# A change to a kernel

A Trainium2 kernel in raw Bass for eight cores. Each change is traced through the code before it is run; then its result is given, and at the end why.

## The inputs

From the reference program:

~~~python
kernel_name = 'mk_sandwich_d1_jaxref_2048_7a04d7'
def setup_inputs(seed: int = 0):
    np.random.seed(seed)
    _w = jnp.asarray
    def _L0_attn_setup():
        import jax, jax.numpy as jnp
        import numpy as np
        import math
        D_MODEL = 2048
        NUM_HEADS = 16
        D_K = D_MODEL // NUM_HEADS
        SEQ_LEN = 2048
        THETA = 10000.0
        BATCH = 2
        def _rope(t):
            S = t.shape[-2]
            dk = t.shape[-1]
            inv_freq = jnp.exp(-math.log(THETA) * jnp.arange(0, dk, 2, dtype=jnp.float32) / dk)
            pos = jnp.arange(S, dtype=jnp.float32)
            freqs = pos[:, None] * inv_freq[None, :]
            cos = jnp.cos(freqs)
            sin = jnp.sin(freqs)
            t1 = t[..., ::2]
            t2 = t[..., 1::2]
            rot = jnp.stack([t1 * cos - t2 * sin, t1 * sin + t2 * cos], axis=-1)
            return rot.reshape(t.shape)
        key = jax.random.key(seed)
        ks = jax.random.split(key, 5)
        std = (2.0 / (D_MODEL + D_MODEL)) ** 0.5
        return {'x': jax.random.normal(ks[0], (BATCH, SEQ_LEN, D_MODEL), dtype=jnp.float32), 'Wq': jax.random.normal(ks[1], (D_MODEL, D_MODEL), dtype=jnp.float32) * std, 'Wk': jax.random.normal(ks[2], (D_MODEL, D_MODEL), dtype=jnp.float32) * std, 'Wv': jax.random.normal(ks[3], (D_MODEL, D_MODEL), dtype=jnp.float32) * std, 'Wo': jax.random.normal(ks[4], (D_MODEL, D_MODEL), dtype=jnp.float32) * std}
    _L0_attn_in = _L0_attn_setup()
    def _L0_ffn_setup():
        import jax, jax.numpy as jnp
        import numpy as np
        HIDDEN = 2048
        INTER = 5632
        B, S = (2, 2048)
        def _ternary(key, shape):
            return jax.random.randint(key, shape, -1, 2).astype(jnp.float32)
        key = jax.random.key(seed)
        ks = jax.random.split(key, 7)
        x = jax.random.normal(ks[0], (B, S, HIDDEN), dtype=jnp.float32)
        gate_w = _ternary(ks[1], (INTER, HIDDEN))
        up_w = _ternary(ks[2], (INTER, HIDDEN))
        down_w = _ternary(ks[3], (HIDDEN, INTER))
        gate_s = jax.random.uniform(ks[4], (INTER,), minval=0.01, maxval=0.1, dtype=jnp.float32)
        up_s = jax.random.uniform(ks[5], (INTER,), minval=0.01, maxval=0.1, dtype=jnp.float32)
        down_s = jax.random.uniform(ks[6], (HIDDEN,), minval=0.01, maxval=0.1, dtype=jnp.float32)
        return {'x': x, 'gate_w': gate_w, 'up_w': up_w, 'down_w': down_w, 'gate_s': gate_s, 'up_s': up_s, 'down_s': down_s}
    _L0_ffn_in = _L0_ffn_setup()
    _d = {
        "L0_attn_x": _L0_attn_in["x"],
        "L0_attn_Wq": _L0_attn_in["Wq"],
        "L0_attn_Wk": _L0_attn_in["Wk"],
        "L0_attn_Wv": _L0_attn_in["Wv"],
        "L0_attn_Wo": _L0_attn_in["Wo"],
        "L0_ffn_gate_w": _L0_ffn_in["gate_w"],
        "L0_ffn_up_w": _L0_ffn_in["up_w"],
        "L0_ffn_down_w": _L0_ffn_in["down_w"],
        "L0_ffn_gate_s": _L0_ffn_in["gate_s"],
        "L0_ffn_up_s": _L0_ffn_in["up_s"],
        "L0_ffn_down_s": _L0_ffn_in["down_s"],
    }
    _x0 = _d["L0_attn_x"]
    _d["L0_attn_x"] = jax.random.normal(jax.random.fold_in(jax.random.key(seed), 1), (2, 4096, 2048), dtype=_x0.dtype)
    del _x0
    return _d
~~~

## The kernel

This version passes the check below. Parts that the changes do not touch are left out, as marked.

~~~python
import math
from contextlib import ExitStack
import numpy as np
import ml_dtypes
import concourse.bass as bass
import concourse.mybir as mybir
from concourse.bass_utils import run_bass_kernel_spmd
F32 = mybir.dt.float32
BF16 = mybir.dt.bfloat16
AF = mybir.ActivationFunctionType
ALU = mybir.AluOpType
B, S, D, H, DK, I = 2, 4096, 2048, 16, 128, 5632
DC = D // 128
# ... lines 14 to 20 stand in the diff
KIB = 1024
def bcast_ap(t, nrep, ncols):
    return bass.AP(t, 0, [[ncols, 128], [0, nrep], [1, ncols]])
class Chain:
    def __init__(self, engine, sem):
        self.engine = engine
        self.sem = sem
        self.n = 0
    def step(self, instruction):
        instruction.then_inc(self.sem, 1)
        self.n += 1
        self.engine.wait_ge(self.sem, self.n)
def build_nc():
# ... lines 34 to 41 left out
    wd_h = nc.dram_tensor("wd", [4, NG, 128, 4, 512], F32, kind="ExternalInput").ap()
    gs_h = nc.dram_tensor("gs", [128, IB], F32, kind="ExternalInput").ap()
    us_h = nc.dram_tensor("us", [128, IB], F32, kind="ExternalInput").ap()
    ds_h = nc.dram_tensor("ds", [D], F32, kind="ExternalInput")
# ... lines 46 to 63 stand in the diff
        ident = e(nc.sbuf_tensor("ident_s", [128, 128], BF16))
# ... lines 65 to 71 stand in the diff
        wk_sb = at("wk_sb", [128, H, DC, 128], BF16, 0)
        xs = [at(f"xs{i}", [128, D], F32, 64 + 8 * i) for i in range(8)]
# ... lines 74 to 111 stand in the diff
        psC = e(nc.psum_tensor("psC", [128, 512], F32))
        psD = e(nc.psum_tensor("psD", [128, 512], F32))
        psE = e(nc.psum_tensor("psE", [128, 1024], F32))
# ... lines 115 to 120 stand in the diff
        xs_ld = [sem(f"xs_ld{i}") for i in range(8)]
        xt_ld = [sem(f"xt_ld{i}") for i in range(2)]
        vx_st = sem("vx_st")
# ... lines 124 to 126 left out
        x_tr = sem("x_tr")
        ln_cp = sem("ln_cp")
        lnq_st = sem("lnq_st")
        wk_ld = [sem(f"wk_ld{h}") for h in range(H)]
# ... lines 131 to 133 left out
        k_read = sem("k_read")
        k_rope = sem("k_rope")
        k_st = [sem(f"k_st{i}") for i in range(4)]
        v_mm = sem("v_mm")
        v_cp = sem("v_cp")
        v_st = [sem(f"v_st{i}") for i in range(4)]
        wq_ld = [sem(f"wq_ld{h}") for h in range(H)]
        lnq_ld = [sem(f"lnq_ld{i}") for i in range(2)]
        q_mm = sem("q_mm")
        q_read = sem("q_read")
        q_rope = sem("q_rope")
        mask_ld = sem("mask_ld")
        ksb_ld = [sem(f"ksb_ld{i}") for i in range(2)]
        vsb_ld = [sem(f"vsb_ld{i}") for i in range(2)]
        sc_mm = sem("sc_mm")
# ... lines 149 to 159 stand in the diff
        o_stat = sem("o_stat")
        o_var = sem("o_var")
# ... lines 162 to 176 left out
        dw_ld = [sem(f"dw_ld{g}") for g in range(NG)]
# ... lines 178 to 182 left out
        d_root = sem("d_root")
        d_scale = sem("d_scale")
# ... lines 185 to 193 stand in the diff
        STEPS += [("K", 0, 0), ("S", 0, 6), ("N", 0, 5), ("T", 0, 4),
                  ("K", 0, 1), ("S", 0, 7), ("N", 0, 6), ("T", 0, 5),
                  ("K", 0, 2), ("N", 0, 7), ("T", 0, 6), ("K", 0, 3), ("T", 0, 7)]
        STEPS += [("R", 0, h) for h in range(4)]
# ... lines 198 to 209 left out
        for s in range(2, 7):
            n_pairs = 12 if s == 2 else 16
            for i in range(n_pairs):
                STEPS += [("V", s, i + 16 - n_pairs), ("K", s, i), ("R", s, i)]
                if i < 12:
# ... lines 215 to 223 stand in the diff
        with nc.Block() as block:
            @block.sync
            def _(sp):
# ... lines 227 to 229 left out
                sp.dma_start(out=ident[:], in_=ident_h).then_inc(scales_ld, 16)
                sp.dma_start(out=mask_sb[:], in_=mask_h).then_inc(mask_ld, 16)
                for i in range(1, 8):
                    sp.dma_start(out=xs[i][:], in_=xk_h[i]).then_inc(xs_ld[i], 16)
                for i in range(2):
                    sp.dma_start(out=tab[i][:], in_=rope_h[i]).then_inc(tab_ld[i], 16)
                ku = vu = 0
                for kind, s, i in STEPS:
# ... lines 238 to 240 left out
                    if kind == "T" and i % 4 == 3:
                        sp.wait_ge(ln_cp, 2 * i + 2)
                        sp.dma_start(out=lnq_scr[i // 4], in_=qst[i // 4 == 1][:]).then_inc(lnq_st, 16)
                    if kind == "R":
                        sp.wait_ge(k_rope, ku + 1)
                        sp.dma_start(out=k_scr[i, :, s * 512:(s + 1) * 512], in_=kout[ku % 4][:]
                                     ).then_inc(k_st[ku % 4], 16)
# ... lines 248 to 253 stand in the diff
                            sp.wait_ge(lnq_st, 16 * 2)
                            for j in range(2):
                                sp.dma_start(out=xt[j][:], in_=xk_h[8 + j]).then_inc(xt_ld[j], 16)
# ... lines 257 to 264 stand in the diff
                            sp.wait_ge(x_norm, 32)
                            for nt in range(2):
                                sp.dma_start(out=lnq[nt][:], in_=lnq_scr[4 * nt:4 * nt + 4].rearrange(
# ... lines 268 to 286 stand in the diff
                for t in range(8):
                    sp.wait_ge(x2_sum, 4 * t + 4)
# ... lines 289 to 292 left out
                sp.wait_ge(hdn_done, 2 * IB)
                sp.dma_start(out=x2s[0][:], in_=x2_scr[0]).then_inc(x2s_ld[0], 16)
                sp.dma_start(out=x2s[1][:], in_=x2_scr[1]).then_inc(x2s_ld[1], 16)
                for t in range(8):
                    sp.wait_ge(fin, t + 1)
                    sp.dma_start(out=out_h[t], in_=x2s[t % 2][:]).then_inc(out_st[t % 2], 16)
                    if t + 2 < 8:
                        sp.wait_ge(out_st[t % 2], 16 * (t // 2 + 1))
                        sp.dma_start(out=x2s[t % 2][:], in_=x2_scr[t + 2]).then_inc(x2s_ld[t % 2], 16)
                sp.wait_ge(out_st[0], 16 * 4)
# ... lines 303 to 324 stand in the diff
                        pool.wait_ge(u_mm, done + 1)
                    pool.dma_start(out=gsb[ib % 3][:], in_=wg_h[ib]).then_inc(gu_ld[ib % 3], 16)
                    pool.dma_start(out=usb[ib % 3][:], in_=wu_h[ib]).then_inc(gu_ld[ib % 3], 16)
# ... lines 328 to 332 left out
                pool.wait_ge(hdn_done, 2 * IB)
                for g in range(8, NG):
                    pool.dma_start(out=dsb[g][:], in_=wd_h[0, g]).then_inc(dw_ld[g], 16)
                for c in range(1, 4):
                    for g in range(NG):
                        pool.wait_ge(d_group, 8 * (NG * (c - 1) + g + 1))
# ... lines 339 to 345 stand in the diff
                    if kind == "T":
                        pair = 4 if i < 8 and i % 2 == 1 else 6
                        before = i - 2 if i <= 8 else i - 1
                        pe.wait_ge(x_norm, i + 1)
                        for half in range(2):
                            if before >= 0:
                                pe.wait_ge(ln_cp, 2 * before + half + 1)
# ... lines 353 to 357 left out
                            tr.then_inc(x_tr, 1)
                    if kind == "K":
                        if s == 0:
                            pe.wait_ge(wk_ld[i], 16)
                        if i == 0:
                            pe.wait_ge(ln_cp, 8 * (s + 1))
                        if ku >= 4:
                            pe.wait_ge(k_read, ku - 3)
                        for dc in range(DC):
                            mm = pe.matmul(bank[ku % 4], wk_sb[:, i, dc, :], lnT[s % 2][:, dc, :],
                                           start=dc == 0, stop=dc == DC - 1)
                        mm.then_inc(k_mm, 1)
                        ku += 1
                    if kind == "V":
# ... lines 372 to 374 left out
                        pe.wait_ge(ln_cp, max(2 * (4 * s + j + 1), 16))
                        if vu >= 2:
                            pe.wait_ge(v_cp, vu - 1)
                        for dc in range(DC):
                            mm = pe.matmul(bank[4 + vu % 2], lnT[s % 2][:, dc, 128 * j:128 * (j + 1)],
# ... lines 380 to 458 stand in the diff
                        b16 = bank[O_BANK[t % 2][2 + half]].bitcast(BF16)
                        for i in range(8):
                            f = 8 * half + i
                            tr = pe.transpose(b16[:, 128 * i:128 * (i + 1)], h2k[:, 128 * f:128 * (f + 1)],
                                              ident[:])
                        tr.then_inc(h2_tr, 1)
# ... lines 465 to 477 stand in the diff
                            pe.wait_ge(o_norm, 4 * (t - 1))
                        if t >= 2 and i >= 2:
                            pe.wait_ge(h2_cp, 2 * (t - 2) + i - 1)
                        for h in range(H):
                            mm = pe.matmul(bank[O_BANK[t % 2][i]], ctxT[t // 4][:, h, 128 * (t % 4):128 * (t % 4 + 1)],
                                           wos[c][:, h, :], start=h == 0, stop=h == H - 1)
                        mm.then_inc(o_mm, 1)
                    if t >= 1:
                        transposes(t - 1)
                for n, (ib, nt) in enumerate(UNITS):
                    if n == 2:
                        transposes(7)
                    if n < 4 or nt == 0:
                        pe.wait_ge(gu_ld[ib % 3], 32 * (ib // 3 + 1))
# ... lines 492 to 502 left out
                    for dc in range(DC):
                        mm = pe.matmul(bank[gb], gsb[ib % 3][:, dc, :], h2T[:, dc, nt * 512:(nt + 1) * 512],
                                       start=dc == 0, stop=dc == DC - 1)
                    mm.then_inc(g_mm, 1)
                    if n >= 4:
                        pe.wait_ge(hdn_done, n - 3)
                    for dc in range(DC):
                        mm = pe.matmul(bank[ub], usb[ib % 3][:, dc, :], h2T[:, dc, nt * 512:(nt + 1) * 512],
                                       start=dc == 0, stop=dc == DC - 1)
                    mm.then_inc(u_mm, 1)
# ... lines 513 to 519 stand in the diff
                for c in range(3):
                    for g in range(NG):
                        pe.wait_ge(dw_ld[g], 16 * (c + 1))
                        for t in range(8):
                            if c == 0 and g == 0 and t == 0:
                                pe.wait_ge(hdn_done, 2 * IB)
# ... lines 526 to 528 left out
                for t in range(8):
                    pe.wait_ge(d_ev, 8 * 2 + t + 1)
                    for g in range(NG):
                        if t == 0:
                            pe.wait_ge(dw_ld[g], 16 * 4)
# ... lines 534 to 540 stand in the diff
                    if kind == "S":
# ... lines 542 to 544 left out
                    if kind == "T":
                        pair = 4 if i < 8 and i % 2 == 1 else 6
                        s, j = divmod(i, 4)
                        if j == 0 and s >= 2:
                            act.wait_ge(lnq_st, 16 * s)
                        for half in range(2):
                            act.wait_ge(x_tr, 2 * i + half + 1)
                            rows = bank[pair + half].bitcast(BF16).rearrange("p (f c) -> p f c", f=8)
                            fs = slice(8 * half, 8 * half + 8)
                            act.copy(qst[s == 1][:, fs, 32 * j:32 * (j + 1)], rows[:, :, 0:32])
# ... lines 555 to 588 stand in the diff
                    act.wait_ge(o_scale, t + 1)
                    if t >= 1:
                        act.wait_ge(x2_st, 16 * t)
                    for i, c in enumerate((2, 3, 0, 1)):
                        act.activation(x2t[:, 512 * c:512 * (c + 1)], bank[O_BANK[t % 2][i]], AF.Identity,
                                       scale=rs[0][:, 0:1], bias=rs[0][:, 1:2]).then_inc(o_norm, 1)
                    act.wait_ge(x2_var, t + 1)
                    act.activation(rs[1][:, 0:1], mv[1][:, 1:2], AF.Sqrt, bias=epsb[:]).then_inc(x2_root, 1)
                    for half in range(2):
                        act.wait_ge(h2_tr, 2 * t + half + 1)
# ... lines 599 to 616 left out
            def _(dve):
                own = Chain(dve, v_own)
                dve.wait_ge(scales_ld, 48)
                def rotate(ps, table, out, read, done, n):
                    dve.tensor_tensor(t1[:], ps, table[:, 0, :], ALU.mult)
                    dve.tensor_tensor(t2[0:64, :], ps[64:128, :], table[0:64, 1, :], ALU.mult)
                    dve.tensor_tensor(t2[64:128, :], ps[0:64, :], table[64:128, 1, :], ALU.mult
                                      ).then_inc(read, 1)
                    dve.wait_ge(read, n + 1)
                    dve.tensor_add(out, t1[:], t2[:]).then_inc(done, 1)
                    dve.wait_ge(done, n + 1)
                ku = 0
                for kind, s, i in STEPS:
# ... lines 630 to 639 left out
                    if kind == "N":
                        dve.wait_ge(x_root, i + 1)
                        own.step(dve.reciprocal(rs[i % 2][:, 0:1], rs[i % 2][:, 0:1]))
                        if i >= 2:
                            dve.wait_ge(x_tr, 2 * i - (2 if i < 8 else 0))
                        dve.tensor_scalar(xbf[i % 2 if i < 8 else 0][:], x[:], mv[i % 2][:, 0:1], rs[i % 2][:, 0:1],
                                          ALU.subtract, ALU.mult).then_inc(x_norm, 1)
                    if kind == "R":
# ... lines 648 to 650 left out
                        if ku >= 4:
# ... lines 652 to 701 stand in the diff
                    return dve.scalar_tensor_tensor(rs[k][:, 1:2], mv[k][:, 0:1], -1.0, rs[k][:, 0:1],
                                                    ALU.mult, ALU.mult).then_inc(done, 1)
                for t in range(8):
# ... lines 705 to 721 left out
                    own.step(dve.reciprocal(rs[1][:, 0:1], rs[1][:, 0:1]))
                    if t >= 1:
                        dve.wait_ge(h2_tr, 2 * t)
# ... lines 725 to 735 stand in the diff
                for c in range(3):
                    for t in range(8):
                        dve.wait_ge(d_group, 8 * (NG * c + NG - 1) + t + 1)
# ... lines 739 to 743 left out
                for t in range(8):
                    dve.wait_ge(d_group, 8 * NG * 3 + NG * (t + 1))
                    vc = vd[:, t, 1536:2048]
                    dve.tensor_tensor(vc, bank[t], ds_bc[:, 1536:2048], ALU.mult).then_inc(d_ev, 1)
# ... lines 748 to 753 left out
                    dve.tensor_tensor(x2s[t % 2][:], x2s[t % 2][:], yd[:], ALU.add).then_inc(fin, 1)
    return nc
def _host_prep(inputs):
# ... lines 757 to 783 left out
    ident = np.eye(128, dtype=ml_dtypes.bfloat16)
# ... lines 785 to 791 left out
    for core in range(8):
        b, c = core // 4, core % 4
        qpos = (128 * np.arange(32)[:, None] + 32 * c + np.arange(32)[None, :]).reshape(-1)
        qpos_all.append((b, qpos))
        own = 32 * c + np.arange(32)
# ... lines 797 to 803 stand in the diff
            "wg": wg_t, "wu": wu_t, "wd": wd_t,
            "gs": gs_t, "us": us_t, "ds": ds, "ident": ident,
            "xn": np.ascontiguousarray(x[b][qpos].reshape(8, 128, D)),
# ... lines 807 to 815 left out
    for core in range(8):
# ... lines 817 to 820 left out
~~~

## The check

Each version is built for the chip and then run in the instruction-level simulator with its race detector on. The run must end, and the outputs must be finite and agree with the reference within bounds. A version can fail by a data race, a semaphore race, a deadlock, NaN or inf, wrong values, a read of memory that it has not written, or a refusal by the build. The simulator fills memory that was never written with NaN and refuses most reads of bytes that still belong to an earlier tile.

## Change 1, to the kernel above

~~~diff
--- before.py
+++ after.py
@@ -14,7 +14,7 @@
 IB = I // 128
 NG = IB // 4
 NQ = 1024
-NVX = 12
+NVX = 11
 NT = NQ // 512
 SCALE = 1.0 / math.sqrt(DK)
 EPS = 1e-5
@@ -46,18 +46,18 @@
     xn_h = nc.dram_tensor("xn", [8, 128, D], F32, kind="ExternalInput").ap()
     ident_h = nc.dram_tensor("ident", [128, 128], BF16, kind="ExternalInput").ap()
     rope_h = nc.dram_tensor("rope", [10, 128, 2, 512], F32, kind="ExternalInput").ap()
-    mask_h = nc.dram_tensor("mask", [128, 32], BF16, kind="ExternalInput").ap()
+    mask_h = nc.dram_tensor("mask", [128, 512], BF16, kind="ExternalInput").ap()
     out_h = nc.dram_tensor("out", [8, 128, D], F32, kind="ExternalOutput").ap()
     lnq_scr = nc.dram_tensor("lnq_scr", [8, 128, DC, 128], BF16).ap()
     k_scr = nc.dram_tensor("k_scr", [H, 128, S], BF16).ap()
-    v_scr = nc.dram_tensor("v_scr", [H // 2, 128, S // 128, 256], BF16).ap()
+    v_scr = nc.dram_tensor("v_scr", [H // 2, 128, S // 128, 258], BF16).ap()
     x2_scr = nc.dram_tensor("x2_scr", [8, 128, D], F32).ap()
     es = ExitStack()
     with es:
         e = es.enter_context
         def sem(name):
             return e(nc.semaphore(name))
-        ones_c = e(nc.sbuf_tensor("ones_c", [128, 128], BF16))
+        rc = e(nc.sbuf_tensor("rc", [128, 4], F32))
         epsb = e(nc.sbuf_tensor("epsb", [128, 1], F32))
         gs_sb = e(nc.sbuf_tensor("gs_sb", [128, IB], F32))
         us_sb = e(nc.sbuf_tensor("us_sb", [128, IB], F32))
@@ -65,7 +65,7 @@
         bst = [e(nc.sbuf_tensor(f"bst{i}", [128, 4, 6], F32)) for i in range(8)]
         mv = [e(nc.sbuf_tensor(f"mv{i}", [128, 2], F32)) for i in range(2)]
         rs = [e(nc.sbuf_tensor(f"rs{i}", [128, 2], F32)) for i in range(2)]
-        mask_sb = e(nc.sbuf_tensor("mask_sb", [128, 32], BF16))
+        mask_sb = e(nc.sbuf_tensor("mask_sb", [128, 512], BF16))
         area = 19 * KIB
         def at(name, shape, dtype, kib):
             return nc.alloc_sbuf_tensor_at(name, shape, dtype, offset=int(area + kib * KIB))
@@ -74,38 +74,38 @@
         wv_sb = at("wv_sb", [128, 4, DC, 512], BF16, 64)
         lnT = [at(f"lnT{i}", [128, DC, 512], BF16, 128 + 16 * i) for i in range(2)]
         xt = [at(f"xt{i}", [128, D], F32, 160 + 8 * i) for i in range(2)]
-        vx = [at(f"vx{i}", [128, 2, 256], BF16, 160 + i) for i in range(12)]
+        vx = [at(f"vx{i}", [128, 2, 258], BF16, 160 + i * 33 / 32) for i in range(NVX)]
         xbf = [at(f"xbf{i}", [128, D], BF16, 188 if i == 1 else 176) for i in range(2)]
         qst = [at(f"qst{i}", [128, DC, 128], BF16, 172 if i == 1 else 180) for i in range(2)]
         kout = [at(f"kout{i}", [128, 512], BF16, 184 + i) for i in range(4)]
-        vout = [at(f"vout{i}", [128, 2, 256], BF16, 188 + i) for i in range(4)]
-        tab = [at(f"tab{i}", [128, 2, 512], F32, 192 + 4 * i) for i in range(2)]
-        t1 = at("t1", [128, 512], F32, 200)
-        t2 = at("t2", [128, 512], F32, 202)
+        vout = [at(f"vout{i}", [128, 2, 258], BF16, 188 + i * 33 / 32) for i in range(4)]
+        tab = [at(f"tab{i}", [128, 2, 512], F32, 192.25 + 4 * i) for i in range(2)]
+        t1 = at("t1", [128, 512], F32, 200.25)
+        t2 = at("t2", [128, 512], F32, 202.25)
         wq_sb = at("wq_sb", [128, H, DC, 128], BF16, 0)
         lnq = [at(f"lnq{i}", [128, 4, DC, 128], BF16, 160 if i == 0 else 128) for i in range(2)]
-        qT = at("qT", [128, H, NQ], BF16, 64)
-        ctxT = [at(f"ctxT{i}", [128, H, 512], BF16, 128 if i == 0 else 176) for i in range(2)]
-        vsb = [at(f"vsb{i}", [128, S // 128, 256], BF16, 96 + 16 * i) for i in range(2)]
-        ksb = [at(f"ksb{i}", [128, S], BF16, 144 + 8 * i) for i in range(2)]
-        esb = [at(f"esb{i}", [128, 1024], BF16, 160 + 2 * i) for i in range(4)]
-        cs = at("cs", [128, 512], F32, 168)
-        dn = at("dn", [128, 512], F32, 170)
-        rr = at("rr", [128, 512], F32, 172)
+        ctxT = [at(f"ctxT{i}", [128, H, 512], BF16, 144 if i == 0 else 176) for i in range(2)]
+        vsb = [at(f"vsb{i}", [128, S // 128, 2, 129], BF16, 64 + 16.25 * i) for i in range(2)]
+        ksb = [at(f"ksb{i}", [128, S], BF16, 97 + 8 * i) for i in range(2)]
+        qT = [at(f"qT{i}", [128, NQ], BF16, 113 + 2 * i) for i in range(3)]
+        esb = [at(f"esb{i}", [128, 1024], BF16, 119 + 2 * i) for i in range(4)]
+        ctxk = [at(f"ctxk{i}", [128, 128], BF16, 127 + i / 4) for i in range(4)]
         wos = [at(f"wos{c}", [128, DC, 512], BF16, 16 * c) for c in range(4)]
         h2T = at("h2T", [128, DC, NQ], BF16, 64)
         xn = [at(f"xn{i}", [128, D], F32, 96 + 8 * i) for i in range(2)]
         x2t = at("x2t", [128, D], F32, 112)
         h2k = at("h2k", [128, D], BF16, 120)
         ds_bc = at("ds_bc", [128, D], F32, 192)
-        hdn = [at(f"hdn{i}", [128, IB // 2, NQ], BF16, 96 * i) for i in range(2)]
-        gsb = [at(f"gsb{i}", [128, DC, 128], BF16, 144 + 8 * i) for i in range(3)]
-        usb = [at(f"usb{i}", [128, DC, 128], BF16, 148 + 8 * i) for i in range(3)]
+        hdn_kib = [0, 8, 16, 24, 32, 40, 48, 56, 96, 104, 112]
+        hdn = [at(f"hdn{g}", [128, 4, NQ], BF16, hdn_kib[g]) for g in range(NG)]
+        gu_kib = [128, 136, 160]
+        gsb = [at(f"gsb{i}", [128, DC, 128], BF16, gu_kib[i]) for i in range(3)]
+        usb = [at(f"usb{i}", [128, DC, 128], BF16, gu_kib[i] + 4) for i in range(3)]
         gt = [at(f"gt{i}", [128, 512], BF16, 168 + i) for i in range(4)]
-        dw_kib = [44, 48, 52, 56, 60, 176, 180, 184, 188, 200, 140]
+        dw_kib = [120, 124, 144, 148, 152, 156, 172, 176, 180, 184, 188]
         dsb = [at(f"dsb{g}", [128, 4, 512], BF16, dw_kib[g]) for g in range(NG)]
         vd = at("vd", [128, 8, D], BF16, 64)
-        x2s = [at(f"x2s{i}", [128, D], F32, 144 + 8 * i) for i in range(2)]
+        x2s = [at(f"x2s{i}", [128, D], F32, 128 + 8 * i) for i in range(2)]
         yd = at("yd", [128, D], F32, 160)
         psA = e(nc.psum_tensor("psA", [128, 1024], F32))
         psB = e(nc.psum_tensor("psB", [128, 1024], F32))
@@ -115,6 +115,8 @@
         bank = [psA[:, 0:512], psA[:, 512:1024], psB[:, 0:512], psB[:, 512:1024],
                 psC[:], psD[:], psE[:, 0:512], psE[:, 512:1024]]
         ones_set = sem("ones_set")
+        vx_ones = sem("vx_ones")
+        vout_ones = sem("vout_ones")
         scales_ld = sem("scales_ld")
         v_own = sem("v_own")
         g_own = sem("g_own")
@@ -149,11 +151,9 @@
         exp_done = sem("exp_done")
         mask_done = sem("mask_done")
         av_mm = sem("av_mm")
-        den_cp = sem("den_cp")
+        ctx_tok = sem("ctx_tok")
+        c_tr = sem("c_tr")
         ctx_cp = sem("ctx_cp")
-        recip = sem("recip")
-        ctx0_done = sem("ctx0_done")
-        ctx1_done = sem("ctx1_done")
         wo_ld = [sem(f"wo_ld{c}") for c in range(4)]
         xn_ld = [sem(f"xn_ld{i}") for i in range(2)]
         o_mm = sem("o_mm")
@@ -185,9 +185,12 @@
         d_norm = sem("d_norm")
         fin = sem("fin")
         out_st = [sem(f"out_st{i}") for i in range(2)]
-        GROUPS = ([(kt, 1, 1024 - 32 * kt) for kt in range(16)]
-                  + [(kt, 2, 1024 - 32 * kt) for kt in range(16, 24, 2)] + [(24, 4, 256), (28, 4, 128)])
-        NGR = len(GROUPS)
+        PAIRS = [(t, kt) for t in range(8) for kt in range(4 * t + 4)]
+        NGR = len(PAIRS) // 8
+        ENDS = {(2 * (t + 1) * (t + 2) - 1) // 8: t for t in range(8)}
+        Q_PART = {0: (0, 0, 3), 1: (0, 3, 6), 2: (0, 6, 8), 3: (0, 8, 10), 4: (0, 10, 12), 5: (0, 12, 14),
+                  6: (0, 14, 16), 10: (1, 0, 4), 11: (1, 4, 8), 12: (1, 8, 12), 13: (1, 12, 16)}
+        Q_BANK = [7, 6, 4, 5]
         STEPS = [("S", 0, 0), ("S", 0, 1), ("N", 0, 0)]
         for t in range(2, 6):
             STEPS += [("S", 0, t), ("N", 0, t - 1), ("T", 0, t - 2)]
@@ -215,9 +218,9 @@
                     STEPS += [("SNT"[i % 3], s + 1, 4 * (s + 1) + i // 3)]
             for i in range(n_pairs, 16):
                 STEPS += [("K", s, i), ("R", s, i)]
+        STEPS += [("V", 7, i) for i in range(16)]
         for h in range(H):
             STEPS += [("K", 7, h), ("R", 7, h)]
-        STEPS += [("V", 7, i) for i in range(16)]
         O_BANK = [[2, 3, 0, 1], [6, 7, 4, 5]]
         UNITS = [(0, 0), (1, 0), (0, 1), (1, 1)] + [(ib, nt) for ib in range(2, IB) for nt in range(NT)]
         U_BANK = [(2, 3), (0, 1), (6, 7), (4, 5)]
@@ -248,6 +251,15 @@
                         ku += 1
                         if i == H - 1:
                             sp.dma_start(out=tab[s % 2][:], in_=rope_h[s + 2]).then_inc(tab_ld[s % 2], 16)
+                        if s == 7 and i == 3:
+                            sp.wait_ge(v_mm, 128)
+                            for j in range(4):
+                                sp.wait_ge(v_st[j], 16 * ((127 - NVX - j) // 4 + 1))
+                            sp.dma_start(out=vsb[0][:], in_=v_scr[0].rearrange("p k (a c) -> p k a c", a=2)
+                                         ).then_inc(vsb_ld[0], 16)
+                            for j in range(2):
+                                sp.wait_ge(k_st[j], 16 * 29)
+                                sp.dma_start(out=ksb[j][:], in_=k_scr[j]).then_inc(ksb_ld[j], 16)
                     if kind == "V":
                         if vu == 16:
                             sp.wait_ge(vx_st, 16 * NVX)
@@ -257,8 +269,8 @@
                         j, q = divmod(i, 4)
                         sp.wait_ge(v_cp, vu + 1)
                         sp.dma_start(out=v_scr[2 * q:2 * q + 2, :, 4 * s + j, :].rearrange("a p c -> p a c"),
-                                     in_=(vx[vu] if vu < NVX else vout[vu % 4])[:]
-                                     ).then_inc(vx_st if vu < NVX else v_st[vu % 4], 16)
+                                     in_=(vx[vu] if vu < NVX else vout[(vu - NVX) % 4])[:]
+                                     ).then_inc(vx_st if vu < NVX else v_st[(vu - NVX) % 4], 16)
                         vu += 1
                         if s == 7 and i == 0:
                             sp.wait_ge(lnq_st, 16 * 8)
@@ -268,19 +280,17 @@
                                     "s p d c -> p s d c")).then_inc(lnq_ld[nt], 16)
                 for i in range(4):
                     sp.wait_ge(k_st[i], 16 * 32)
-                    sp.wait_ge(v_st[i], 16 * (128 - NVX) // 4)
-                sp.wait_ge(v_mm, 128)
-                for h in range(H):
+                for h in range(2, H):
                     if h % 2 == 0:
                         if h >= 4:
                             sp.wait_ge(av_mm, NGR * (h - 2))
-                        sp.dma_start(out=vsb[(h // 2) % 2][:], in_=v_scr[h // 2]
+                        sp.dma_start(out=vsb[(h // 2) % 2][:],
+                                     in_=v_scr[h // 2].rearrange("p k (a c) -> p k a c", a=2)
                                      ).then_inc(vsb_ld[(h // 2) % 2], 16)
-                    if h >= 2:
-                        sp.wait_ge(av_mm, NGR * (h - 1))
+                    sp.wait_ge(av_mm, NGR * (h - 1))
                     sp.dma_start(out=ksb[h % 2][:], in_=k_scr[h]).then_inc(ksb_ld[h % 2], 16)
                 sp.wait_ge(av_mm, NGR * H)
-                sp.wait_ge(ctx1_done, H)
+                sp.wait_ge(c_tr, 8 * H)
                 sp.dma_start(out=ds_bc[:], in_=bass.AP(ds_h, 0, [[0, 128], [1, D]])).then_inc(ds_ld, 16)
                 sp.dma_start(out=xn[0][:], in_=xn_h[0]).then_inc(xn_ld[0], 16)
                 sp.dma_start(out=xn[1][:], in_=xn_h[1]).then_inc(xn_ld[1], 16)
@@ -303,22 +313,24 @@
                 sp.wait_ge(out_st[1], 16 * 4)
             @block.gpsimd
             def _(pool):
-                pool.memset(ones_c[:], 1.0).then_inc(ones_set, 1)
                 pool.memset(epsb[:], EPS).then_inc(ones_set, 1)
+                for i in range(NVX):
+                    pool.memset(bass.AP(vx[i], 128, [[516, 128], [129, 4], [1, 1]]), 1.0).then_inc(vx_ones, 1)
                 pool.wait_ge(xs_ld[2], 16)
                 for q in range(4):
                     for h in range(4 * q, 4 * q + 4):
                         pool.dma_start(out=wk_sb[:, h, :, :], in_=wk_h[h]).then_inc(wk_ld[h], 16)
                     pool.wait_ge(x_norm, 2 * q + 2)
                     pool.dma_start(out=wv_sb[:, q, :, :], in_=wv_h[q]).then_inc(wv_ld[q], 16)
+                pool.wait_ge(x_tr, 16)
+                for i in range(4):
+                    pool.memset(bass.AP(vout[i], 128, [[516, 128], [129, 4], [1, 1]]), 1.0).then_inc(vout_ones, 1)
                 for h in range(H):
                     pool.wait_ge(k_mm, 7 * H + h + 1)
                     pool.dma_start(out=wq_sb[:, h, :, :], in_=wq_h[h]).then_inc(wq_ld[h], 16)
-                pool.wait_ge(q_mm, 2 * H)
                 for c in range(4):
-                    pool.wait_ge(av_mm, NGR * (2 * c + 1))
+                    pool.wait_ge(q_mm, 2 * (4 * c + 4))
                     pool.dma_start(out=wos[c][:], in_=wo_h[c]).then_inc(wo_ld[c], 16)
-                pool.wait_ge(av_mm, NGR * H)
                 for ib in range(IB):
                     if ib >= 3:
                         done = max(n for n, u in enumerate(UNITS) if u[0] == ib - 3)
@@ -339,7 +351,7 @@
                         pool.dma_start(out=dsb[g][:], in_=wd_h[c, g]).then_inc(dw_ld[g], 16)
             @block.tensor
             def _(pe):
-                pe.wait_ge(ones_set, 2)
+                pe.wait_ge(mask_ld, 16)
                 pe.wait_ge(scales_ld, 48)
                 ku = vu = 0
                 for kind, s, i in STEPS:
@@ -380,79 +392,73 @@
                                            wv_sb[:, q, dc, :], start=dc == 0, stop=dc == DC - 1)
                         mm.then_inc(v_mm, 1)
                         vu += 1
-                for u in range(2 * H):
+                def queries(u, first, last):
                     h, nt = divmod(u, 2)
-                    if h == 0:
-                        pe.wait_ge(lnq_ld[nt], 16)
-                    if nt == 0:
+                    if first == 0:
+                        if h == 0:
+                            pe.wait_ge(lnq_ld[nt], 16)
                         pe.wait_ge(wq_ld[h], 16)
-                    if u < 4:
-                        pe.wait_ge(k_read, 128)
-                    else:
-                        pe.wait_ge(q_read, u - 3)
-                    for dc in range(DC):
-                        mm = pe.matmul(bank[u % 4], wq_sb[:, h, dc, :], lnq[nt][:, :, dc, :],
+                        if u >= 4:
+                            pe.wait_ge(q_read, u)
+                    for dc in range(first, last):
+                        mm = pe.matmul(bank[Q_BANK[u] if u < 4 else 7], wq_sb[:, h, dc, :], lnq[nt][:, :, dc, :],
                                        start=dc == 0, stop=dc == DC - 1)
-                    mm.then_inc(q_mm, 1)
-                pe.wait_ge(v_cp, 128)
-                slot = [psA, psB]
+                    if last == DC:
+                        mm.then_inc(q_mm, 1)
                 def scores(b):
                     h, g = divmod(b, NGR)
-                    kt, tiles, n = GROUPS[g]
                     if g == 0:
                         pe.wait_ge(ksb_ld[h % 2], 16 * (h // 2 + 1))
                         pe.wait_ge(q_rope, 2 * (h + 1))
                     if b >= 2:
                         pe.wait_ge(exp_done, b - 1)
-                    else:
-                        pe.wait_ge(q_read, 2 * H - 2 + 2 * b)
-                    for i in range(max(tiles, 2)):
-                        if tiles == 1:
-                            k, q, w, at_ = kt, 32 * kt + i * (n // 2), n // 2, 512 * i
-                        else:
-                            k, q, w, at_ = kt + i, 32 * kt, n, (512 if tiles == 2 else n) * i
-                        mm = pe.matmul(slot[b % 2][:, at_:at_ + w], ksb[h % 2][:, 128 * k:128 * (k + 1)],
-                                       qT[:, h, q:q + w], start=True, stop=True)
+                    for i in range(8):
+                        t, kt = PAIRS[8 * g + i]
+                        mm = pe.matmul((psA, psB)[b % 2][:, 128 * i:128 * (i + 1)],
+                                       ksb[h % 2][:, 128 * kt:128 * (kt + 1)],
+                                       qT[h % 3][:, 128 * t:128 * (t + 1)], start=True, stop=True)
                     mm.then_inc(sc_mm, 1)
                 def values(b):
                     h, g = divmod(b, NGR)
-                    kt, tiles, n = GROUPS[g]
-                    eb = esb[b % 4]
-                    def half(hf, k, col, q, w):
-                        v = bass.AP(vsb[(h // 2) % 2], k * 256 + (h % 2) * 128,
-                                    [[(S // 128) * 256, 128], [1, 128]])
-                        last = 15 if hf == 0 else 31
-                        pe.matmul((psC if hf == 0 else psD)[:, q:q + w], v, eb[:, col:col + w],
-                                  start=k == 0, stop=k == last)
-                        return pe.matmul(bank[6 + hf][:, q:q + w], ones_c[:], eb[:, col:col + w],
-                                         start=k == 0, stop=k == last)
                     if g == 0:
                         pe.wait_ge(vsb_ld[(h // 2) % 2], 16 * (h // 4 + 1))
-                        pe.wait_ge(mask_done, b + 1)
-                        if h >= 1:
-                            pe.wait_ge(ctx0_done, h)
-                        half(0, 0, 0, 0, 512)
-                        if h >= 1:
-                            pe.wait_ge(den_cp, h)
-                            pe.wait_ge(ctx_cp, h)
-                        mm = half(1, 0, 512, 0, 512)
-                    elif tiles == 1:
-                        pe.wait_ge(exp_done, b + 1)
-                        w0 = 512 - 32 * kt
-                        half(1, kt, w0, 0, 512)
-                        pe.wait_ge(mask_done, b + 1)
-                        mm = half(0, kt, 0, 32 * kt, w0)
-                    else:
-                        pe.wait_ge(mask_done, b + 1)
-                        for i in range(tiles):
-                            mm = half(1, kt + i, (n + 32) * i, 32 * (kt + i) - 512, n - 32 * i)
+                    pe.wait_ge(exp_done, b + 1)
+                    for i in range(8):
+                        t, kt = PAIRS[8 * g + i]
+                        if kt == 0 and 8 * h + t >= 2:
+                            pe.wait_ge(ctx_tok, 8 * h + t - 1)
+                        if kt == 4 * t:
+                            pe.wait_ge(mask_done, 8 * h + t + 1)
+                        mm = pe.matmul(bank[4 + t % 2][:, 0:129], esb[b % 4][:, 128 * i:128 * (i + 1)],
+                                       vsb[(h // 2) % 2][:, kt, h % 2, :], start=kt == 0, stop=kt == 4 * t + 3)
                     mm.then_inc(av_mm, 1)
+                def turn(h, t):
+                    n = 8 * h + t
+                    pe.wait_ge(ctx_tok, n + 1)
+                    if t % 4 == 0 and n >= 4:
+                        pe.wait_ge(ctx_cp, 2 * h + t // 4)
+                    pe.transpose(bank[6].bitcast(BF16)[:, 128 * t:128 * (t + 1)], ctxk[n % 4][:], ident[:]
+                                 ).then_inc(c_tr, 1)
+                pe.wait_ge(ln_cp, 64)
+                pe.wait_ge(v_cp, 128)
+                for u in range(4):
+                    queries(u, 0, DC)
+                pe.wait_ge(k_read, 128)
                 scores(0)
                 scores(1)
+                pe.wait_ge(q_read, 4)
                 for b in range(NGR * H):
+                    h, g = divmod(b, NGR)
                     if b + 2 < NGR * H:
                         scores(b + 2)
+                    if h + 2 < H and g in Q_PART:
+                        nt, first, last = Q_PART[g]
+                        queries(2 * (h + 2) + nt, first, last)
                     values(b)
+                    for lag in (2, 3):
+                        t = ENDS.get((b - lag) % NGR)
+                        if b >= lag and t is not None and lag == (2 if t == 7 else 3):
+                            turn((b - lag) // NGR, t)
                 def transposes(t):
                     pe.wait_ge(h2_tok, t + 1)
                     for half in range(2):
@@ -465,13 +471,12 @@
                 for t in range(8):
                     for i, c in enumerate((2, 3, 0, 1)):
                         if t == 0 and i == 0:
-                            pe.wait_ge(ctx0_done, H)
+                            pe.wait_ge(ctx_cp, 2 * H - 1)
                             pe.wait_ge(exp_done, NGR * H)
+                        if t == 0 and i == 1:
+                            turn(H - 1, 7)
                         if t == 1 and i == 0:
-                            pe.wait_ge(den_cp, H)
-                            pe.wait_ge(ctx_cp, H)
-                        if t == 4 and i == 0:
-                            pe.wait_ge(ctx1_done, H)
+                            pe.wait_ge(ctx_cp, 2 * H)
                         if t == 0:
                             pe.wait_ge(wo_ld[c], 16)
                         if t >= 2 and i == 0:
@@ -513,7 +518,7 @@
                 def down(c, g, t):
                     for j in range(4):
                         ib = 4 * g + j
-                        mm = pe.matmul(bank[t], hdn[ib // 22][:, ib % 22, 128 * t:128 * (t + 1)],
+                        mm = pe.matmul(bank[t], hdn[g][:, j, 128 * t:128 * (t + 1)],
                                        dsb[g][:, j, :], start=ib == 0, stop=ib == IB - 1)
                     mm.then_inc(d_group, 1)
                 pe.wait_ge(silu, 2 * IB)
@@ -534,7 +539,8 @@
                         down(3, g, t)
             @block.scalar
             def _(act):
-                act.wait_ge(ones_set, 2)
+                act.wait_ge(ones_set, 1)
+                act.wait_ge(vx_ones, NVX)
                 act.wait_ge(scales_ld, 48)
                 vu = 0
                 for kind, s, i in STEPS:
@@ -555,34 +561,19 @@
                             act.copy(lnT[s % 2][:, fs, 128 * j:128 * (j + 1)], rows).then_inc(ln_cp, 1)
                     if kind == "V":
                         act.wait_ge(v_mm, vu + 1)
+                        if vu == NVX:
+                            act.wait_ge(vout_ones, 4)
                         if vu >= NVX + 4:
-                            act.wait_ge(v_st[vu % 4], 16 * ((vu - NVX) // 4))
-                        vo = vx[vu] if vu < NVX else vout[vu % 4]
-                        act.copy(vo[:].rearrange("p a c -> p (a c)"), bank[4 + vu % 2]).then_inc(v_cp, 1)
+                            act.wait_ge(v_st[(vu - NVX) % 4], 16 * ((vu - NVX) // 4))
+                        vo = vx[vu] if vu < NVX else vout[(vu - NVX) % 4]
+                        act.copy(bass.AP(vo, 0, [[516, 128], [129, 4], [1, 128]]),
+                                 bank[4 + vu % 2].rearrange("p (a c) -> p a c", a=4)).then_inc(v_cp, 1)
                         vu += 1
-                slot = [psA, psB]
-                def copy_ctx(h):
-                    act.wait_ge(av_mm, NGR * (h + 1))
-                    if h >= 1:
-                        act.wait_ge(ctx1_done, h)
-                    act.copy(cs[:], psD[:]).then_inc(ctx_cp, 1)
                 for b in range(NGR * H):
-                    h, g = divmod(b, NGR)
-                    kt, tiles, n = GROUPS[g]
-                    if g == 1 and h >= 1:
-                        copy_ctx(h - 1)
                     act.wait_ge(sc_mm, b + 1)
                     if b >= 4:
                         act.wait_ge(av_mm, b - 3)
-                    if tiles == 4:
-                        act.activation(esb[b % 4][:, 0:4 * n], slot[b % 2][:, 0:4 * n], AF.Exp, scale=SCALE
-                                       ).then_inc(exp_done, 1)
-                    else:
-                        w = n // 2 if tiles == 1 else n
-                        act.activation(esb[b % 4][:, 0:2 * w].rearrange("p (a c) -> p a c", a=2),
-                                       bass.AP(slot[b % 2], 0, [[1024, 128], [512, 2], [1, w]]),
-                                       AF.Exp, scale=SCALE).then_inc(exp_done, 1)
-                copy_ctx(H - 1)
+                    act.activation(esb[b % 4][:], (psA, psB)[b % 2][:], AF.Exp, scale=SCALE).then_inc(exp_done, 1)
                 for t in range(8):
                     act.wait_ge(o_var, t + 1)
                     act.activation(rs[0][:, 0:1], mv[0][:, 1:2], AF.Sqrt, bias=epsb[:]).then_inc(o_root, 1)
@@ -652,50 +643,51 @@
                             dve.wait_ge(k_st[ku % 4], 16 * (ku // 4))
                         rotate(bank[ku % 4], tab[s % 2], kout[ku % 4][:], k_read, k_rope, ku)
                         ku += 1
+                def rotate_queries(u):
+                    h, nt = divmod(u, 2)
+                    dve.wait_ge(q_mm, u + 1)
+                    rotate(bank[Q_BANK[u] if u < 4 else 7], tab[nt], qT[h % 3][:, 512 * nt:512 * (nt + 1)],
+                           q_read, q_rope, u)
+                def finish(h, t):
+                    n = 8 * h + t
+                    acc = bank[4 + t % 2]
+                    dve.wait_ge(av_mm, NGR * h + (2 * (t + 1) * (t + 2) - 1) // 8 + 1)
+                    own.step(dve.reciprocal(rc[:, n % 4:n % 4 + 1], acc[:, 128:129]))
+                    if n >= 4:
+                        dve.wait_ge(c_tr, n - 3)
+                    dve.tensor_scalar(ctxk[n % 4][:], acc[:, 0:128], rc[:, n % 4:n % 4 + 1], None, ALU.mult
+                                      ).then_inc(ctx_tok, 1)
+                def copy_half(h, half):
+                    dve.wait_ge(c_tr, 8 * h + 4 * half + 4)
+                    dve.tensor_copy(ctxT[half][:, h, :], bank[6].bitcast(BF16)[:, 512 * half:512 * (half + 1)]
+                                    ).then_inc(ctx_cp, 1)
                 for i in range(2):
                     dve.wait_ge(tab_ld[i], 16 * 5)
-                for u in range(2 * H):
-                    h, nt = divmod(u, 2)
-                    dve.wait_ge(q_mm, u + 1)
-                    rotate(bank[u % 4], tab[nt], qT[:, h, 512 * nt:512 * (nt + 1)], q_read, q_rope, u)
+                for u in range(4):
+                    rotate_queries(u)
                 dve.wait_ge(mask_ld, 16)
-                def reciprocals(n, src):
-                    q = slice(128 * n, 128 * (n + 1))
-                    dve.reciprocal(rr[:, q], src[:, q]).then_inc(recip, 1)
-                def copy_den(h):
-                    dve.wait_ge(av_mm, NGR * (h + 1))
-                    dve.tensor_copy(dn[:], bank[7]).then_inc(den_cp, 1)
-                    dve.wait_ge(den_cp, h + 1)
-                def second_half(h):
-                    dve.wait_ge(recip, 8 * h + 8)
-                    dve.wait_ge(ctx_cp, h + 1)
-                    dve.tensor_mul(ctxT[1][:, h, :], cs[:], rr[:]).then_inc(ctx1_done, 1)
-                    dve.wait_ge(ctx1_done, h + 1)
                 for b in range(NGR * H):
                     h, g = divmod(b, NGR)
-                    kt, tiles, n = GROUPS[g]
-                    if g == 0 and h >= 1:
-                        copy_den(h - 1)
-                    dve.wait_ge(exp_done, b + 1)
-                    ed = bass.AP(esb[b % 4], 0, [[1024, 128], [n + 32, tiles], [1, 32]])
-                    dve.tensor_mul(ed, ed, bass.AP(mask_sb, 0, [[32, 128], [0, tiles], [1, 32]])
-                                   ).then_inc(mask_done, 1)
-                    if h >= 1 and 1 <= g <= 4:
-                        reciprocals(g - 1, dn)
-                    if h >= 1 and g == 5:
-                        second_half(h - 1)
-                    if 17 <= g <= 20:
-                        if g == 17:
-                            dve.wait_ge(av_mm, NGR * h + 16)
-                        reciprocals(g - 17, bank[6])
-                    if g == 21:
-                        dve.wait_ge(recip, 8 * h + 4)
-                        dve.tensor_mul(ctxT[0][:, h, :], psC[:], rr[:]).then_inc(ctx0_done, 1)
-                        dve.wait_ge(ctx0_done, h + 1)
-                copy_den(H - 1)
-                for n in range(4):
-                    reciprocals(n, dn)
-                second_half(H - 1)
+                    if g in ENDS:
+                        p = 128 * (2 * (ENDS[g] + 1) * (ENDS[g] + 2) - 4 - 8 * g)
+                        dve.wait_ge(exp_done, b + 1)
+                        ed = esb[b % 4][:, p:p + 512]
+                        dve.tensor_mul(ed, ed, mask_sb[:]).then_inc(mask_done, 1)
+                    if b >= 1 and (b - 1) % NGR in ENDS:
+                        finish((b - 1) // NGR, ENDS[(b - 1) % NGR])
+                    if g == 2 and h >= 1:
+                        if h == 1:
+                            for i in range(4):
+                                dve.wait_ge(k_st[i], 16 * 32)
+                                dve.wait_ge(v_st[i], 16 * ((127 - NVX - i) // 4 + 1))
+                            dve.wait_ge(lnq_st, 16 * 8)
+                        copy_half(h - 1, 1)
+                    if g == 8:
+                        copy_half(h, 0)
+                    if h + 2 < H and g in (7, 13):
+                        rotate_queries(2 * (h + 2) + (g == 13))
+                finish(H - 1, 7)
+                copy_half(H - 1, 1)
                 def scale_rows(k, roots, n, done):
                     dve.wait_ge(roots, n)
                     own.step(dve.reciprocal(rs[k][:, 0:1], rs[k][:, 0:1]))
@@ -725,11 +717,11 @@
                     dve.tensor_scalar(h2k[:], x2t[:], mv[1][:, 0:1], rs[1][:, 0:1], ALU.subtract, ALU.mult
                                       ).then_inc(h2_tok, 1)
                 for n, (ib, nt) in enumerate(UNITS):
-                    if (ib, nt) == (IB // 2, 0):
+                    if (ib, nt) == (32, 0):
                         dve.wait_ge(x2_st, 16 * 8)
                     dve.wait_ge(silu, n + 1)
                     dve.wait_ge(u_mm, n + 1)
-                    dve.scalar_tensor_tensor(hdn[ib // 22][:, ib % 22, nt * 512:(nt + 1) * 512],
+                    dve.scalar_tensor_tensor(hdn[ib // 4][:, ib % 4, nt * 512:(nt + 1) * 512],
                                              bank[U_BANK[n % 4][1]], us_sb[:, ib:ib + 1], gt[n % 4][:],
                                              ALU.mult, ALU.mult).then_inc(hdn_done, 1)
                 dve.wait_ge(ds_ld, 16)
@@ -797,7 +789,9 @@
         in_tile = np.concatenate([own, np.setdiff1d(np.arange(128), own)])
         kpos = (128 * np.arange(32)[:, None] + in_tile[None, :]).reshape(-1)
         rope = np.stack([rope_t(p) for p in list(kpos.reshape(8, 512)) + list(qpos.reshape(2, 512))])
-        mask = (in_tile[:, None] <= own[None, :]).astype(ml_dtypes.bfloat16)
+        tiles = 128 * np.arange(4)
+        mask = ((tiles[None, :, None] + in_tile[:, None, None] <= (tiles[:, None] + own[None, :]).reshape(-1))
+                .reshape(128, 512).astype(ml_dtypes.bfloat16))
         in_maps.append({
             "xk": np.ascontiguousarray(x[b][kpos].reshape(32, 128, D)),
             "wq": wq_t, "wk": wk_t, "wv": wv_t, "wo": wo_t,
~~~

### Trace

1. Hunks in order:
 - NVX becomes 11; mask is [128,512]; v_scr rows are 258 wide; `ones_c` goes, `rc` arrives.
 - SBUF map: vx, vout, tab, t1, t2 shift; ctxT, vsb, ksb, qT (three slots), esb, ctxk, hdn, gsb, usb, dsb, x2s move.
 - Semaphores vx_ones, vout_ones, ctx_tok, c_tr replace den_cp, recip, ctx0_done, ctx1_done.
 - PAIRS, ENDS, Q_PART and Q_BANK are new; V of s=7 precedes K of s=7.
 - sync: early loads of vsb[0] and ksb[0..1]; the head loop starts at 2.
 - gpsimd: ones memsets; wos waits on q_mm; the av_mm wait before gsb is removed.
 - tensor: queries interleaved, context transposed through bank 6. scalar: strided V copy, full exp. vector: mask, finish, copy_half. Host: wide mask.

2. Space. The named tensors need rc 16, epsb 4, gs and us 352, ident 256, bst 768, mv and rs 32, mask 1024: 2452 bytes, or 2624 when each is padded to 32. The 19 KiB base, less 16 KiB of scratch, leaves 3072. t2 ends at 19+204.25 = 223.25 KiB = 228608 bytes, below 229376. vx[10] ends at 160 KiB + 10·1056 + 1032 = 11592 bytes, under 172 (qst[1]). vout[3] ends 4200 bytes past 188, under 192.25. vsb is 16512 bytes: 64 to 80.125 and 80.25 to 96.375; ksb 97 to 113, qT to 119, esb to 127, ctxk to 128. All fit.

3. V with ones. The memset AP hits elements 128, 257, 386, 515; the copy AP `[[516,128],[129,4],[1,128]]` fills the rest. ACT waits `vx_ones` 11 before any copy. vout overlaps xbf[1] (188 to 192): do the memsets destroy live data? `pool.wait_ge(x_tr, 16)` means tiles 0 to 7 are transposed, and later tiles use xbf[0]. ACT waits `vout_ones` 4 at vu=11. T for tile 7 stands in STEPS before any V printed, so this wait cannot block it.

4. Counts. vu 11 to 127 gives 117 stores: slot 0 has 30, the others 29. `(127 - NVX - j) // 4 + 1` gives 116//4+1 = 30, then 29, 29, 29. At vu=15 ACT waits 16·1 on slot 0. Correct.

5. Reordered V7. At V(7,0) sync overwrites lnT[0] with lnq[1]. The K7 waits no longer precede it. It still waits `v_cp` 113, so the V(7,0) matmul has finished, and matmuls complete in program order per the Trainium skill's TensorE page; K6 and V6 are therefore done. V7 and K7 read lnT[1] at 144. For lnq[0] at 160, x_norm 32 frees xt, lnq_st 128 frees qst[1], and vx_st was waited for at vu=16.

6. Early loads at R(7,3). Does `k_st[j]` 16·29 cover heads 0 and 1? Head j is store 4·7+1 = 29 on k_st[j], and none later on that semaphore has been issued. v_mm 128 frees wv_sb; all v_st and vx_st are full, so v_scr is completely written. vsb_ld and ksb_ld then count 16·(h//4+1) and 16·(h//2+1), matching. At h=2 vsb[1] loads into free wv space.

7. Queries. Units 0 to 3 use banks 7, 6, 4, 5 after ln_cp 64 and v_cp 128, so T and V banks are idle. K banks 0 to 3 become score slots after k_read 128. `pe.wait_ge(q_read, 4)` precedes values. Later units use bank 7 and wait `q_read, u`. Unit 2(h+2) ends at g=6 and DVE rotates at g=7; the next ends at g=13, rotated at g=13 from a matmul issued before values(13). Slot (h+2)%3 last held head h-1, whose scores precede this q_mm on PE. wos[c] waits q_mm 8(c+1), which releases exactly heads 4c to 4c+3.

8. Groups. Totals after each t are 4, 12, 24, 40, 60, 84, 112, 144, so NGR=18 and ENDS keys are 0, 1, 2, 4, 7, 10, 13, 17. Diagonal starts 0, 8, 20, 36, 56, 80, 108, 140 lie wholly in those groups at offsets 0 or 4 tiles, so p is 0 or 512. The mask compares 128a+in_tile with 128r+own, the required order. Values wait mask_done at kt=4t, before the first masked read. esb reuse waits av_mm b-3, after the masked reads.

9. Accumulators. Bank 4+t%2 restarts for n only after ctx_tok n-1, that is finish(n-2). Group 1 holds the start of t=2: PE needs finish(0), which DVE issues at b=1 after mask 1, needing exp 1 and av_mm 1. No cycle. Head 1 group 0 starts t=1 at i=4: it needs finish(0,7), issued by DVE at b=18 after its mask, needing av_mm 18. No cycle. One accumulation at a time owns a bank, so start bits do not collide.

10. Transposes. Turns fall at b offsets 3, 4, 5, 7, 10, 13, 16, and 19 for t=7. Bank 6 holds both halves: can DVE read one half while PE writes the other? turn(h,4) waits ctx_cp 2h+1, after copy_half(h,0); turn(h,0) waits 2h, after copy_half(h-1,1). The bank never has both. Cycle check: copy_half(h,0) at DVE g=8 needs c_tr 8h+4, issued by PE at g=7. copy_half(h-1,1) at g=2 needs the turn at PE g=1, which needs finish at DVE g=0. ctxk reuse waits c_tr n-3; finish(h,3) at g=5 needs turn(h-1,7) at g=1. The last turn is issued in the output stage, t=0 i=1; t=1 waits ctx_cp 32 before banks 6, 7, 4, 5.

11. Destinations. ctxT[0] (144 to 160) is lnT[1], finished with K7. ctxT[1] (176 to 192) covers kout, vout and qst[0]: DVE waits k_st, v_st and lnq_st first. ds_bc over tab waits c_tr 128, after every rotation. xn over vsb and ksb waits av_mm 288.

12. Operands. vsb for odd heads starts on a 2-byte boundary, legal for bf16 by the Trainium skill's SBUF page on operand alignment. The exp reads two PSUM banks at once, which the advanced-details page allows. finish has one PSUM tensor plus an SBUF scalar, and `own.step` waits for the reciprocal.

13. FFN. The removed av_mm wait matters for gsb at 128, 136, 160: these were lnq, freed by q_mm 32, which the wos loop waited for; ctxT[0] is not touched. dsb[0..7] have their immediate wait in lines left out, but the ib loop has already waited for u_mm of unit ib 5, past every projection and h2k transpose on PE; dsb 8 to 10 wait hdn_done. hdn group 8 (96) begins at ib=32, where x2_st 128 is waited for. x2s over gsb waits hdn_done 2·IB, after all g and u matmuls.

14. Nothing followed leads to a failure. The riskiest new access is the sharing of bank 6 between PE and DVE, closed by `pe.wait_ge(ctx_cp, 2 * h + t // 4)`. Remaining doubt lies in the lines left out. The forecast is a pass.

Verdict before the run: it passes the check (chance of passing: 87 in 100).

### Result

The version passed the check. It also gave the right result on a Trainium2 chip.

## Why change 1 passed

A near version failed with a data race:

~~~text
PsumBankConflict: PSUM bank conflict (core 0): DVE READ(psC) and the earlier PE WRITE(psC) both use PSUM bank 4, partitions 0-31, and nothing orders them: the earlier instruction is PE instruction #4726 and engine DVE is only synchronized with PE instructions through #4707.
Prior Instruction I-6424 :  PE Matmult out=[dt.float32@psC_set+256:[[512, 128], [1, 129]]] in=[dt.bfloat16@vsb0_89_set+774:[[8256, 128], [1, 129]], dt.bfloat16@esb1_97_set+896:[[1024, 128], [1, 128]]] start_tensor_calc=False stop_tensor_calc=False tile_size=(128, 128) tile_position=(0, 0)  update:S[av_mm]++1
[cut]
~~~

From that version to this one:

~~~diff
--- before.py
+++ after.py
@@ -406,7 +406,4 @@
                     if last == DC:
                         mm.then_inc(q_mm, 1)
-                def accumulator(n):
-                    c = 256 * (n // 2 % 2)
-                    return bank[4 + n % 2][:, c:c + 129]
                 def scores(b):
                     h, g = divmod(b, NGR)
@@ -429,9 +426,9 @@
                     for i in range(8):
                         t, kt = PAIRS[8 * g + i]
-                        if kt == 0 and 8 * h + t >= 4:
-                            pe.wait_ge(ctx_tok, 8 * h + t - 3)
+                        if kt == 0 and 8 * h + t >= 2:
+                            pe.wait_ge(ctx_tok, 8 * h + t - 1)
                         if kt == 4 * t:
                             pe.wait_ge(mask_done, 8 * h + t + 1)
-                        mm = pe.matmul(accumulator(t), esb[b % 4][:, 128 * i:128 * (i + 1)],
+                        mm = pe.matmul(bank[4 + t % 2][:, 0:129], esb[b % 4][:, 128 * i:128 * (i + 1)],
                                        vsb[(h // 2) % 2][:, kt, h % 2, :], start=kt == 0, stop=kt == 4 * t + 3)
                     mm.then_inc(av_mm, 1)
@@ -439,6 +436,6 @@
                     n = 8 * h + t
                     pe.wait_ge(ctx_tok, n + 1)
-                    if t % 4 == 0 and h >= 1:
-                        pe.wait_ge(ctx_cp, 2 * (h - 1) + t // 4 + 1)
+                    if t % 4 == 0 and n >= 4:
+                        pe.wait_ge(ctx_cp, 2 * h + t // 4)
                     pe.transpose(bank[6].bitcast(BF16)[:, 128 * t:128 * (t + 1)], ctxk[n % 4][:], ident[:]
                                  ).then_inc(c_tr, 1)
@@ -459,6 +456,8 @@
                         queries(2 * (h + 2) + nt, first, last)
                     values(b)
-                    if b >= 3 and (b - 3) % NGR in ENDS:
-                        turn((b - 3) // NGR, ENDS[(b - 3) % NGR])
+                    for lag in (2, 3):
+                        t = ENDS.get((b - lag) % NGR)
+                        if b >= lag and t is not None and lag == (2 if t == 7 else 3):
+                            turn((b - lag) // NGR, t)
                 def transposes(t):
                     pe.wait_ge(h2_tok, t + 1)
@@ -652,10 +651,10 @@
                 def finish(h, t):
                     n = 8 * h + t
-                    acc, c = bank[4 + t % 2], 256 * (t // 2 % 2)
+                    acc = bank[4 + t % 2]
                     dve.wait_ge(av_mm, NGR * h + (2 * (t + 1) * (t + 2) - 1) // 8 + 1)
-                    own.step(dve.reciprocal(rc[:, n % 4:n % 4 + 1], acc[:, c + 128:c + 129]))
+                    own.step(dve.reciprocal(rc[:, n % 4:n % 4 + 1], acc[:, 128:129]))
                     if n >= 4:
                         dve.wait_ge(c_tr, n - 3)
-                    dve.tensor_scalar(ctxk[n % 4][:], acc[:, c:c + 128], rc[:, n % 4:n % 4 + 1], None, ALU.mult
+                    dve.tensor_scalar(ctxk[n % 4][:], acc[:, 0:128], rc[:, n % 4:n % 4 + 1], None, ALU.mult
                                       ).then_inc(ctx_tok, 1)
                 def copy_half(h, half):
@@ -677,5 +676,5 @@
                     if b >= 1 and (b - 1) % NGR in ENDS:
                         finish((b - 1) // NGR, ENDS[(b - 1) % NGR])
-                    if g == 3 and h >= 1:
+                    if g == 2 and h >= 1:
                         if h == 1:
                             for i in range(4):
~~~

Context accumulators alternate between two PSUM banks while DVE drains them, so PE can easily write a bank that DVE is reading. Here each bank holds one accumulator, `bank[4 + t % 2][:, 0:129]`, and a query tile's first matmul passes `pe.wait_ge(ctx_tok, 8 * h + t - 1)`. That count includes the finish of the bank's previous tile, two tiles back. In the other direction, `finish` waits for `av_mm` of its own last group.

The near version put two accumulators in a bank, at columns 0 and 256, and waited only for `8 * h + t - 3`, from the fifth tile on. Its message names a PE write at psC+256 with `vsb0` offset 774 = 3·258 and `esb1` offset 896 = 7·128. That is t=2, kt=3, the last matmul of group 1. DVE is ordered only behind PE #4707, 19 instructions earlier: 8 of `values(1)`, 3 of `queries` and 8 of `scores(3)`. So #4707 ends `values(0)`, which raises `av_mm` to 1, and the unordered DVE read of psC is `finish(0, 0)`, which waits only for that count.

The message names a bank and partitions, and `finish(0, 0)` reads columns 0 to 128 while the write starts at 256: columns need not overlap, the same bank and partitions are enough. The Trainium skill's PSUM page says the same, by bank and quadrant.

Bank 6 has the same shape. The near wait let head h's `turn(h, 0)` pass after only `2 * (h - 1) + 1` copies, so `copy_half(h-1, 1)` could still be reading; now it needs `2 * h`. That pair was not run as a reported fault.

The trace in hindsight. The forecast was right. Step 9 decided it: "Bank 4+t%2 restarts for n only after ctx_tok n-1". It speaks of start bits rather than the bank conflict, but the wait it names closes both; step 10 asks the bank question for bank 6 and closes it. Step 9 is false at "after mask 1, needing exp 1" if the numbers are semaphore counts, as the `av_mm 1` beside them is (as group numbers from zero they would hold): at b=1 DVE first masks group 1, waiting `exp_done` 2, and so raises `mask_done` to 2. The conclusion stands, since `scores(1)` is issued before the value loop. Step 13 rests partly on left-out lines for the first dsb loads, and step 3 on "any V printed". The pass shows those waits suffice in the simulator; the chip run, separately, gave the right result.

To carry over. When accumulators in PSUM alternate between an engine that writes and one that drains, check that the first write into a bank waits for the drain of every earlier tile in that bank and its partitions, not just of the same columns.
